# PSUM bank choice for the first batch's first half of attention keys, across TensorE, ScalarE and VectorE

A Trainium2 kernel in raw Bass, reviewed for correctness before it was run.

## The reference

~~~python
import numpy as np
import jax
import jax.numpy as jnp
def _softmax(x, axis=-1):
    return jax.nn.softmax(x, axis=axis)
def _gelu(x):
    return jax.nn.gelu(x, approximate=True)
def _silu(x):
    return jax.nn.silu(x)
def _sigmoid(x):
    return jax.nn.sigmoid(x)
def _layernorm(x, axis=-1, eps=1e-05):
    m = jnp.mean(x, axis=axis, keepdims=True)
    v = jnp.var(x, axis=axis, keepdims=True)
    return (x - m) / jnp.sqrt(v + eps)
def _scatter_add(tgt, idx, src, axis=0):
    return tgt.at[idx].add(src)
def _segment_sum(src, seg, n):
    return jax.ops.segment_sum(src, seg, n)
kernel_name = 'mk_decoder_preln_d1_seqx_r4_a886c4'
def setup_inputs(seed: int=0):
    np.random.seed(seed)
    _w = jnp.asarray
    def _rec_inputs():
        import jax
        import jax.numpy as jnp
        _rk = jax.random.key(seed)
        x = 7.22e-05 + 1 * jax.random.normal(jax.random.fold_in(_rk, 1), (4, 1024, 256), jnp.float32)
        _lenS = 1024 - jax.random.randint(jax.random.fold_in(_rk, 7), (4,), 0, max(1, 1024 // 4) + 1, jnp.int32)
        _lenS2 = 77 - jax.random.randint(jax.random.fold_in(_rk, 8), (4,), 0, max(1, 77 // 4) + 1, jnp.int32)
        _ctx_1024P = jax.random.normal(jax.random.fold_in(_rk, 11), (4, 16, 256), jnp.float32)
        _ctx_1024c = jax.random.dirichlet(jax.random.fold_in(_rk, 511), 0.3 * jnp.ones((16,), jnp.float32), (4, 77))
        _ctx_1024t = jnp.einsum('bsk,bkd->bsd', _ctx_1024c, _ctx_1024P)
        _ctx_1024t = _ctx_1024t * jax.lax.rsqrt(jnp.mean(jnp.square(_ctx_1024t)) + 1e-12) * 0.953939
        ctx_1024 = 0.00191187 + 0.999416 * (_ctx_1024t + 0.3 * jax.random.normal(jax.random.fold_in(_rk, 611), (4, 77, 256), jnp.float32))
        return (x, ctx_1024)
    x, ctx_1024 = _rec_inputs()
    def _L0_attn_setup():
        import jax, jax.numpy as jnp
        import numpy as np
        B, T, D, R = (4, 512, 256, 64)
        key = jax.random.key(seed)
        ks = jax.random.split(key, 13)
        x = jax.random.normal(ks[0], (B, T, D), jnp.float32)
        WQ = jax.random.normal(ks[1], (D, D), jnp.float32) * 0.02
        WK = jax.random.normal(ks[2], (D, D), jnp.float32) * 0.02
        WO = jax.random.normal(ks[3], (D, D), jnp.float32) * 0.02
        Winv = jnp.eye(D, dtype=jnp.float32) + 0.01 * jax.random.normal(ks[4], (D, D), jnp.float32)
        U_b = jax.random.normal(ks[5], (D, R), jnp.float32) * 0.02
        V_b = jax.random.normal(ks[6], (D, R), jnp.float32) * 0.02
        W_b = jax.random.normal(ks[7], (D, R), jnp.float32) * 0.02
        bias_b = jnp.zeros((D,), jnp.float32)
        U_t = jax.random.normal(ks[8], (D, R), jnp.float32) * 0.02
        V_t = jax.random.normal(ks[9], (D, R), jnp.float32) * 0.02
        W_t = jax.random.normal(ks[10], (D, R), jnp.float32) * 0.02
        X_t = jax.random.normal(ks[11], (D, R), jnp.float32) * 0.02
        bias_t = jnp.zeros((D,), jnp.float32)
        alpha_bi = jnp.float32(0.5)
        alpha_tri = jnp.float32(0.5)
        return {'x': x, 'WQ': WQ, 'WK': WK, 'WO': WO, 'Winv': Winv, 'U_b': U_b, 'V_b': V_b, 'W_b': W_b, 'bias_b': bias_b, 'U_t': U_t, 'V_t': V_t, 'W_t': W_t, 'X_t': X_t, 'bias_t': bias_t, 'alpha_bi': alpha_bi, 'alpha_tri': alpha_tri}
    _L0_attn_all = _L0_attn_setup()
    _L0_attn_in = {k: v for k, v in _L0_attn_all.items() if k in ('WQ', 'WK', 'WO', 'Winv', 'U_b', 'V_b', 'W_b', 'bias_b', 'U_t', 'V_t', 'W_t', 'X_t', 'bias_t', 'alpha_bi', 'alpha_tri')}
    del _L0_attn_all
    def _L0_xattn_setup():
        import jax, jax.numpy as jnp
        import numpy as np
        EPS = 1e-06
        def _rmsnorm(x, w, eps=EPS):
            x32 = x.astype(jnp.float32)
            var = jnp.mean(x32 * x32, axis=-1, keepdims=True)
            return (x32 * jax.lax.rsqrt(var + eps)).astype(x.dtype) * w
        key = jax.random.key(seed)
        ks = jax.random.split(key, 6)
        B, S, K, H = (4, 512, 64, 256)
        return {'hidden_states': jax.random.normal(ks[0], (B, S, H), jnp.float32), 'memory_state': jax.random.normal(ks[1], (B, K, H), jnp.float32), 'q_w': jax.random.normal(ks[2], (H, H), jnp.float32) * (1.0 / np.sqrt(H)), 'k_w': jax.random.normal(ks[3], (H, H), jnp.float32) * (1.0 / np.sqrt(H)), 'norm_w': jnp.ones((H,), jnp.float32), 'gate_w': jax.random.normal(ks[4], (H, H), jnp.float32) * 0.02, 'gate_b': jnp.zeros((H,), jnp.float32)}
    _L0_xattn_all = _L0_xattn_setup()
    _L0_xattn_in = {k: v for k, v in _L0_xattn_all.items() if k in ('q_w', 'k_w', 'norm_w', 'gate_w', 'gate_b')}
    del _L0_xattn_all
    def _L0_ffn_setup():
        import jax, jax.numpy as jnp
        import numpy as np
        BLOCK = 16
        _GRID = jnp.array([0.0, 0.5, 1.0, 1.5, 2.0, 3.0, 4.0, 6.0], dtype=jnp.float32)
        _MID = jnp.array([0.25, 0.75, 1.25, 1.75, 2.5, 3.5, 5.0], dtype=jnp.float32)
        def fp4_quant_dequant(x):
            shape = x.shape
            xb = x.reshape(shape[:-1] + (shape[-1] // BLOCK, BLOCK))
            scale = jnp.max(jnp.abs(xb), axis=-1, keepdims=True) / 6.0
            scale = jnp.maximum(scale, jnp.float32(1e-12))
            xn = xb / scale
            idx = jnp.searchsorted(_MID, jnp.abs(xn))
            q = _GRID[idx] * jnp.sign(xn) * scale
            return q.reshape(shape)
        def fp4_linear(x, w):
            xq = fp4_quant_dequant(x)
            wq = fp4_quant_dequant(w)
            return jnp.einsum('bsk,nk->bsn', xq, wq)
        key = jax.random.key(seed)
        k1, k2, k3, k4 = jax.random.split(key, 4)
        H, I = (256, 704)
        x = jax.random.normal(k1, (4, 1024, H), dtype=jnp.float32)
        w_gate = jax.random.normal(k2, (I, H), dtype=jnp.float32) * 0.02
        w_up = jax.random.normal(k3, (I, H), dtype=jnp.float32) * 0.02
        w_down = jax.random.normal(k4, (H, I), dtype=jnp.float32) * 0.02
        return {'x': x, 'w_gate': w_gate, 'w_up': w_up, 'w_down': w_down}
    _L0_ffn_all = _L0_ffn_setup()
    _L0_ffn_in = {k: v for k, v in _L0_ffn_all.items() if k in ('w_gate', 'w_up', 'w_down')}
    del _L0_ffn_all
    return {'x': x, 'ctx_1024': ctx_1024, 'L0_attn_WQ': _L0_attn_in['WQ'], 'L0_attn_WK': _L0_attn_in['WK'], 'L0_attn_WO': _L0_attn_in['WO'], 'L0_attn_Winv': _L0_attn_in['Winv'], 'L0_attn_U_b': _L0_attn_in['U_b'], 'L0_attn_V_b': _L0_attn_in['V_b'], 'L0_attn_W_b': _L0_attn_in['W_b'], 'L0_attn_bias_b': _L0_attn_in['bias_b'], 'L0_attn_U_t': _L0_attn_in['U_t'], 'L0_attn_V_t': _L0_attn_in['V_t'], 'L0_attn_W_t': _L0_attn_in['W_t'], 'L0_attn_X_t': _L0_attn_in['X_t'], 'L0_attn_bias_t': _L0_attn_in['bias_t'], 'L0_attn_alpha_bi': _L0_attn_in['alpha_bi'], 'L0_attn_alpha_tri': _L0_attn_in['alpha_tri'], 'L0_xattn_q_w': _L0_xattn_in['q_w'], 'L0_xattn_k_w': _L0_xattn_in['k_w'], 'L0_xattn_norm_w': _L0_xattn_in['norm_w'], 'L0_xattn_gate_w': _L0_xattn_in['gate_w'], 'L0_xattn_gate_b': _L0_xattn_in['gate_b'], 'L0_ffn_w_gate': _L0_ffn_in['w_gate'], 'L0_ffn_w_up': _L0_ffn_in['w_up'], 'L0_ffn_w_down': _L0_ffn_in['w_down']}
def reference(x, ctx_1024, L0_attn_WQ, L0_attn_WK, L0_attn_WO, L0_attn_Winv, L0_attn_U_b, L0_attn_V_b, L0_attn_W_b, L0_attn_bias_b, L0_attn_U_t, L0_attn_V_t, L0_attn_W_t, L0_attn_X_t, L0_attn_bias_t, L0_attn_alpha_bi, L0_attn_alpha_tri, L0_xattn_q_w, L0_xattn_k_w, L0_xattn_norm_w, L0_xattn_gate_w, L0_xattn_gate_b, L0_ffn_w_gate, L0_ffn_w_up, L0_ffn_w_down):
    import jax
    import jax.numpy as jnp
    def _L0_attn_ref(x, WQ, WK, WO, Winv, U_b, V_b, W_b, bias_b, U_t, V_t, W_t, X_t, bias_t, alpha_bi, alpha_tri):
        import jax, jax.numpy as jnp
        import numpy as np
        B, T, D, R = (4, 512, 256, 64)
        Tlen = x.shape[1]
        Q = x @ WQ.T
        K = x @ WK.T
        invQ = Q @ Winv.T
        invK = K @ Winv.T
        counts = jnp.arange(1, Tlen + 1, dtype=x.dtype)[None, :, None]
        z = jnp.cumsum(x, axis=1) / counts
        fwd_r = Q @ V_b * jnp.cumsum(K @ W_b, axis=1)
        inv_r = jnp.cumsum(invK @ V_b, axis=1) * (invQ @ W_b)
        tri_r = Q @ V_t * jnp.cumsum(K @ W_t, axis=1) * (z @ X_t)
        sum_fwd = fwd_r @ U_b.T + counts * bias_b
        sum_inv = inv_r @ U_b.T + counts * bias_b
        sum_tri = tri_r @ U_t.T + counts * bias_t
        out = (sum_fwd + alpha_bi * sum_inv + alpha_tri * sum_tri) / counts
        return out @ WO.T
    def _L0_xattn_ref(hidden_states, memory_state, q_w, k_w, norm_w, gate_w, gate_b):
        import jax, jax.numpy as jnp
        import numpy as np
        EPS = 1e-06
        def _rmsnorm(x, w, eps=EPS):
            x32 = x.astype(jnp.float32)
            var = jnp.mean(x32 * x32, axis=-1, keepdims=True)
            return (x32 * jax.lax.rsqrt(var + eps)).astype(x.dtype) * w
        B, S, H = hidden_states.shape
        K = memory_state.shape[1]
        scale = 1.0 / np.sqrt(H)
        normed = _rmsnorm(hidden_states, norm_w)
        v_pool = jnp.concatenate([normed, memory_state], axis=1)
        q = jnp.einsum('bsh,oh->bso', normed, q_w)
        k = jnp.einsum('bth,oh->bto', v_pool, k_w)
        logits = jnp.einsum('bsd,btd->bst', q, k) * scale
        local = jnp.tril(jnp.ones((S, S), bool))
        mask = jnp.concatenate([local, jnp.ones((S, K), bool)], axis=1)
        logits = jnp.where(mask[None], logits, -jnp.inf)
        attn = jax.nn.softmax(logits, axis=-1)
        h_tilde = jnp.einsum('bst,bth->bsh', attn, v_pool)
        alpha = jax.nn.sigmoid(jnp.einsum('bsh,oh->bso', hidden_states, gate_w) + gate_b)
        return (1.0 - alpha) * hidden_states + alpha * h_tilde
    def _L0_ffn_ref(x, w_gate, w_up, w_down):
        import jax, jax.numpy as jnp
        import numpy as np
        BLOCK = 16
        _GRID = jnp.array([0.0, 0.5, 1.0, 1.5, 2.0, 3.0, 4.0, 6.0], dtype=jnp.float32)
        _MID = jnp.array([0.25, 0.75, 1.25, 1.75, 2.5, 3.5, 5.0], dtype=jnp.float32)
        def fp4_quant_dequant(x):
            shape = x.shape
            xb = x.reshape(shape[:-1] + (shape[-1] // BLOCK, BLOCK))
            scale = jnp.max(jnp.abs(xb), axis=-1, keepdims=True) / 6.0
            scale = jnp.maximum(scale, jnp.float32(1e-12))
            xn = xb / scale
            idx = jnp.searchsorted(_MID, jnp.abs(xn))
            q = _GRID[idx] * jnp.sign(xn) * scale
            return q.reshape(shape)
        def fp4_linear(x, w):
            xq = fp4_quant_dequant(x)
            wq = fp4_quant_dequant(w)
            return jnp.einsum('bsk,nk->bsn', xq, wq)
        gate = fp4_linear(x, w_gate)
        y = fp4_linear(x, w_up)
        h = jax.nn.silu(gate) * y
        return fp4_linear(h, w_down)
    x = x + _L0_attn_ref(_layernorm(x, axis=-1), L0_attn_WQ, L0_attn_WK, L0_attn_WO, L0_attn_Winv, L0_attn_U_b, L0_attn_V_b, L0_attn_W_b, L0_attn_bias_b, L0_attn_U_t, L0_attn_V_t, L0_attn_W_t, L0_attn_X_t, L0_attn_bias_t, L0_attn_alpha_bi, L0_attn_alpha_tri)
    x = x + _L0_xattn_ref(_layernorm(x, axis=-1), ctx_1024, L0_xattn_q_w, L0_xattn_k_w, L0_xattn_norm_w, L0_xattn_gate_w, L0_xattn_gate_b)
    x = x + _L0_ffn_ref(_layernorm(x, axis=-1), L0_ffn_w_gate, L0_ffn_w_up, L0_ffn_w_down)
    return x
_drawn_inputs = setup_inputs
def setup_inputs(seed=0):
    import zlib
    import numpy as np
    out = dict(_drawn_inputs(seed))
    spreads = {'L0_attn_bias_b': (0.0, 0.8),
     'L0_attn_bias_t': (0.0, 2.0),
     'L0_xattn_norm_w': (1.0, 0.6),
     'L0_xattn_gate_b': (0.0, 2.0)}
    factors = {'L0_attn_WQ': 8.0,
     'L0_attn_WK': 8.0,
     'L0_attn_Winv': 8.0,
     'L0_attn_U_b': 8.0,
     'L0_attn_V_b': 8.0,
     'L0_attn_W_b': 8.0,
     'L0_attn_U_t': 24.212,
     'L0_attn_V_t': 28.387,
     'L0_attn_W_t': 24.876,
     'L0_attn_X_t': 24.214,
     'L0_ffn_w_gate': 12.703,
     'L0_ffn_w_up': 11.451,
     'L0_ffn_w_down': 11.289,
     'ctx_1024': 8.0,
     'L0_xattn_q_w': 8.0,
     'L0_xattn_k_w': 8.0,
     'L0_xattn_gate_w': 8.0}
    for name, (base, spread) in spreads.items():
        noise = np.random.default_rng([zlib.crc32(name.encode()), seed]).standard_normal(out[name].shape)
        drawn = base * np.exp(spread * noise) if base else spread * noise
        out[name] = jnp.asarray(drawn.astype(out[name].dtype))
    for name, factor in factors.items():
        out[name] = (out[name] * factor).astype(out[name].dtype)
    return out
~~~

## The kernel before

This version failed with a data race:

~~~text
PsumBankConflict: PSUM bank conflict (core 0): PE WRITE(ps) and the earlier Activation READ(ps) both use PSUM bank 1, partitions 0-31, and nothing orders them: the earlier instruction is Activation instruction #40 and engine PE is only synchronized with Activation instructions through #38. Two engines may not access one 2048-byte PSUM bank within the same 32-partition quadrant at the same time, reads included and whether or not their bytes overlap (here partitions 0-127 on Activation and 0-127 on PE): the bank is one single-ported RAM per partition and the hardware does not arbitrate. On trn2 the NEFF runs to completion and NRT reports TRAINIUM_NC_ERROR_TYPE_PSUM_COLLISION (NRT_EXEC_COMPLETED_WITH_ERR, code 1004), a colliding read can return corrupted data and a colliding Activation or DVE write is mostly dropped; measured for every pairing of a PE write, an Activation read or write and a DVE read or write in one block, clean across quadrants and across banks. Order the two with a semaphore wait, or put them on different banks. (neuron-cc's scheduler fences such pairs, in a pass concourse does not run; Tile serializes the accesses to each PSUM bank.)
Prior Instruction I-1008 : ACT Activation out=[dt.float32@ctx_keys_set+308:[[616, 128], [1, 308]]] in=[dt.float32@ps_set+512:[[4096, 128], [1, 308]], 0, 1, 0] func=ActivationFunctionType.Copy  update:S[prep_copies]++1
[cut]
~~~

Parts that the change does not touch are left out, as marked.

~~~python
from contextlib import ExitStack
import concourse.bass as bass
from concourse import mybir
F32 = mybir.dt.float32
F32R = mybir.dt.float32r
BF16 = mybir.dt.bfloat16
I32 = mybir.dt.int32
ALU = mybir.AluOpType
ACT = mybir.ActivationFunctionType
AX = mybir.AxisListType
P = 128
LN_EPS = 1e-5
RMS_EPS = 1e-6
QBLOCK = 16
FP4_TOP = 6.0
SCALE_FLOOR = 1e-12
TIE_DOWN = 1.0 + 2.0 ** -22
TIE_LESS = 1.0 - 2.0 ** -22
EXPONENT_BITS = 0x7F800000
ROUNDER = 1.5 * 2.0 ** 22
GRID_SLOPE = (0.17 * 2.0 ** 22) ** 0.5
GRID_FLOOR = 1.3 * 2.0 ** 22
MASKED = -1.0e30
START = 1
RAW_PIECES = 5
WARM_UP = (12, 7)
FIRST_WARM = 3
FIRST_LOGITS = (2, 3)
def decoder_layer(nc, x, ctx_in, WQ, WK, WO, Winv, U_b, V_b, W_b, bias_b, U_t, V_t, W_t, X_t, bias_t,
                  alpha_bi, alpha_tri, q_w, k_w, norm_w, gate_w, gate_b, w_gate, w_up, w_down, out):
    B, S, D = x.shape
    C = ctx_in.shape[1]
    R = U_b.shape[1]
    I = w_gate.shape[0]
    KD = D // P
    TPB = S // P
    NT = B * TPB
    HALF = TPB // 2
    HTOK = HALF * P
    KI = -(-I // P)
    ILAST = I - (KI - 1) * P
    CHUNKS = [(lo, min(2 * P, I - lo)) for lo in range(0, I, 2 * P)]
    NCH = len(CHUNKS)
    XB = D // QBLOCK
    HB = I // QBLOCK
    CTX0 = P - C
    PAD = C % 2
    OWN = PAD + C
    SCALE = float(D) ** -0.5
    assert D == 2 * P and HTOK == 512 and R == 64 and C <= P and NCH == 3 and I % QBLOCK == 0
    chunks = [[list(range(c, min(c + 4, i + 2))) for c in range(0, i + 2, 4)] for i in range(TPB)]
    chunk0 = [sum(len(c) for c in chunks[:i]) for i in range(TPB + 1)]
    CPB = chunk0[TPB]
    NT_BANK = (0, 1, 6, 7)
    KEYS_BANK = (1, 6)
    FIRST_GATES = [[], [], [], [], [4, 5], [], [6, 7], [], [], []]
    GATES = [[0, 1], [2, 3], [], [], [4, 5], [], [6, 7], [], [], []]
    with ExitStack() as ctx:
        def sb(name, shape, dt=F32):
            return ctx.enter_context(nc.sbuf_tensor(name, shape, dt))
        def sem(name):
            return ctx.enter_context(nc.semaphore(name))
# ... lines 63 to 85 left out
        X = sb("X", [P, NT, D])
# ... lines 87 to 89 left out
        shift1 = sb("shift1", [P, TPB])
        xn_sums = sb("xn_sums", [P, HALF * D + 2 * HTOK])
        xn = xn_sums[:, 0:HALF * D].rearrange("p (t d) -> p t d", t=HALF)
        scan_keys = xn_sums[:, HALF * D:HALF * D + HTOK]
        scan_rest = xn_sums[:, HALF * D + HTOK:HALF * D + 2 * HTOK]
        fwd_tri = sb("fwd_tri", [P, HTOK])
        inv_z = sb("inv_z", [P, HTOK])
        ranks = sb("ranks", [P, S])
        st2 = sb("st2", [P, HALF, 6])
# ... lines 99 to 101 left out
        nT_h, nT_l = (sb(n, [P, KD, S], F32R) for n in ("nT_h", "nT_l"))
        keys_h, keys_l = (sb(n, [P, KD, OWN + S], F32R) for n in ("keys_h", "keys_l"))
        V = sb("V", [P, TPB, D])
        hid = sb("hid", [P, TPB, D])
# ... lines 106 to 120 left out
        RAW = 2 * KI * D + KD * I
        RPB = RAW // B
        RBLK = RPB // QBLOCK
        raw = early[:, :, :].rearrange("p a n -> p (a n)")
        wg_r = raw[:, 0:KI * D].rearrange("p (a n) -> p a n", a=KI)
        wu_r = raw[:, KI * D:2 * KI * D].rearrange("p (a n) -> p a n", a=KI)
        wd_r = raw[:, 2 * KI * D:RAW].rearrange("p (a n) -> p a n", a=KD)
        assert RAW <= 9 * KD * D and RPB % QBLOCK == 0 and RAW % B == 0
        wm = sb("wm", [P, RPB])
        wsc = sb("wsc", [P, 4, RBLK])
        parts = sb("parts", [P, 4 * KD * I], F32R)
        wgu_h, wgu_l = (parts[:, t * 2 * KD * I:(t + 1) * 2 * KD * I].rearrange("p (k n) -> p k n", k=KD) for t in range(2))
        def wgu_pieces(w, t):
            k, s_ = t % KD, t // KD
            whole, (lo, width) = 2 * CHUNKS[-1][0], CHUNKS[-1]
            return (w[:, k, 0:whole].rearrange("p (c s n) -> p c s n", c=NCH - 1, s=2)[:, :, s_, :],
                    w[:, k, whole + s_ * width:whole + (s_ + 1) * width])
        xq_parts = sb("xq_parts", [P, 4 * KD * P], F32R)
        xq_h, xq_l = (xq_parts[:, t * 2 * KD * P:(t + 1) * 2 * KD * P].rearrange("p (u k n) -> p u k n", u=2, k=KD)
                      for t in range(2))
        def rooms(t, *widths):
            at, pieces = 0, []
            for w_ in widths:
                pieces.append(t[:, at:at + KD * w_].rearrange("p (k n) -> p k n", k=KD))
                at += KD * w_
            assert at <= t.shape[1]
            return pieces
        xnT_h, xnT_l, proj_h, proj_l, att_h, att_l = rooms(parts, HTOK, HTOK, 7 * R, 7 * R, D, D)
        gwT_h, gwT_l = rooms(xq_parts, D, D)
        xn1 = hid[:, HALF:TPB, :]
        xnT1_h, xnT1_l = (t[:, :, :].rearrange("p k n -> p (k n)")[:, 0:KD * HTOK].rearrange("p (k n) -> p k n", k=KD)
                          for t in (keys_h, keys_l))
        FIRST_NT_BANK = (2, 3)
        prob_flat = prob[:, :, :].rearrange("p a n -> p (a n)")
        rkq, ub2, ut, xt, ctxT = rooms(prob_flat, 6 * R, 2 * R, R, R, B * C)
        rkq_g = rkq.rearrange("p k (g n) -> p k g n", g=2)
        def is_first(b):
            return isinstance(b, int) and b == 0
        def over(t, *shape):
            size, f = 1, t
            for n_ in shape:
                size *= n_
            if len(t.shape) == 3:
                f = t[:, :, :].rearrange("p a n -> p (a n)")
            elif len(t.shape) == 4:
                f = t[:, :, :, :].rearrange("p a b n -> p (a b n)")
            f = f[:, 0:size]
            return f if len(shape) == 1 else f.rearrange("p (a n) -> p a n", a=shape[0])
        wdT_h, wdT_l = (t[:, :, :].rearrange("p k n -> p (k n)")[:, 0:KI * D].rearrange("p (a n) -> p a n", a=KI)
                        for t in (keys_h, keys_l))
        sg, hh, hy = (over(prob, 3, I)[:, k, :] for k in range(3))
        hmag, ht = (over(probT, 2, I)[:, k, :] for k in range(2))
        hq_wide = over(probT, 2 * I + KI * P)[:, 2 * I:2 * I + KI * P]
        hq = hq_wide[:, 0:I]
        hsq, hm = (hmag.bitcast(BF16)[:, k * I:(k + 1) * I] for k in range(2))
        xh0, xh1, xy, xmag = (nrm[:, k, :] for k in range(4))
        xsq, xm = (xmag.bitcast(BF16)[:, k * D:(k + 1) * D] for k in range(2))
        xq = dmix[:, 2, :]
        down_out = gz[:, 0, :]
        xh = (xh0, xh1)
        nT_h_flat, nT_l_flat = (t[:, :, :].rearrange("p k n -> p (k n)") for t in (nT_h, nT_l))
        hqT_h = [nT_h_flat[:, u * KI * P:(u + 1) * KI * P] for u in range(2)]
        hqT_l = [nT_l_flat[:, u * KI * P:(u + 1) * KI * P] for u in range(2)]
        assert KI == 6 and 2 * KI * P <= KD * S and 2 * ILAST == P
        LAST = NT - 1
        HALVES = (slice(0, 3 * P), slice(3 * P, I))
        end_flat = V[:, :, :].rearrange("p t d -> p (t d)")
        end_ht, end_hq = end_flat[:, 0:I], end_flat[:, I:I + KI * P]
        end_mags = nrm[:, HALF:TPB, :].rearrange("p t d -> p (t d)").bitcast(BF16)
        end_sq, end_m = end_mags[:, 0:I], end_mags[:, I:2 * I]
        def scales_of(t, c):
            return t[:, c.start // QBLOCK:c.stop // QBLOCK]
        xs = sb("xs", [P, 4, XB])
        ps = ctx.enter_context(nc.psum_tensor("ps", [P, 8, 512], F32))
        flat = ps[:, :, :].rearrange("p b n -> p (b n)")
        x_peak, x_inv = (ps[:, 3, k * XB:(k + 1) * XB] for k in range(2))
        h_peak, h_inv, h_scale0, h_scale1 = (ps[:, 3, 2 * XB + k * HB:2 * XB + (k + 1) * HB] for k in range(4))
# ... lines 198 to 242 left out
        s_keys_made = sem("keys_made")
        s_keys_h = sem("keys_h")
        s_keys_l = sem("keys_l")
        s_ctx_keys_h = sem("ctx_keys_h")
        s_ctx_keys_l = sem("ctx_keys_l")
# ... lines 248 to 306 left out
        NORM_PARTS = (slice(0, NT - 2 * TPB), slice(NT - 2 * TPB, NT - TPB), slice(NT - TPB, NT - HALF), slice(NT - HALF, NT))
        x_v = x.rearrange("b (t p) d -> b p t d", p=P)
        out_v = out.rearrange("b (t p) d -> (b t) p d", p=P)
        def rows(w):
            return w.rearrange("(j p) n -> p j n", p=P)
        def pairs_of(t):
            return t.rearrange("p (g n) -> p g n", g=2)
        def bilinear_sums(m):
            return pairs_of(ps[:, m, 0:6 * R])[:, :, 0:2 * R]
        def trilinear_sums(m):
            return pairs_of(ps[:, m, 0:6 * R])[:, :, 2 * R:3 * R]
        block = ctx.enter_context(nc.Block())
        @block.sync
# ... lines 320 to 353 left out
        def _(pool):
# ... lines 355 to 447 left out
            def raw_by_blocks(b, row):
                for blocks, _, part in raw_pieces(b):
                    blk = part.rearrange("p (b k) -> p b k", k=QBLOCK)
                    last = g.tensor_tensor(blk, blk, wsc[:, row, blocks].unsqueeze(2).broadcast_to(
                        [P, RBLK // RAW_PIECES, QBLOCK]), ALU.mult)
                return last
            def raw_with_rounder(b, op):
                for _, cols, part in raw_pieces(b):
                    last = g.tensor_tensor(part, part, wm[:, cols], op)
                return last
            def raw_scaled(b):
                wait_apart(0, s_raw_scales, b + 1)
# ... lines 460 to 473 left out
            def batch(b, more, ahead=False):
                if not is_first(b):
                    sum_half(b, 0)
                values_half(b, 1)
                base_tiles(b, (0, 1))
                if is_first(b):
                    rstd_half(3, 1)
                base_tiles(b, (2, 3))
# ... lines 482 to 551 left out
                round_h(n)
            with pool.Fori(4, TPB - 1) as n:
                step(n)
            rstd3_part(2)
            with pool.Fori(TPB - 1, TPB + 1) as n:
                step(n)
            rstd3_part(3)
            with pool.Fori(TPB + 1, NT - 3) as n:
                step(n)
            for n in range(NT - 3, NT - 1):
                add_down(n - 4)
                round_h(n)
            add_down(LAST - 4)
            c = HALVES[1]
            pool.wait_ge(s_hmag, LAST + 2)
            g.tensor_tensor(end_ht[:, c], hy[:, c], end_m[:, c], ALU.add).then_inc(s_end_added, 1)
            pool.wait_ge(s_end_added, 1)
            g.tensor_tensor(end_ht[:, c], end_ht[:, c], end_m[:, c], ALU.subtract).then_inc(s_end_rounded, 1)
            add_down(LAST - 3)
            add_down(LAST - 2)
        @block.scalar
        def _(act):
            a = nc.scalar
            for s_ in (s_exp, s_probT, s_down_copied):
                a.sem_inc(s_, START)
            def xnT_half(q, h):
                for j in range(2):
                    act.wait_ge(s_xn_turned, q * 2 + (j + 1))
                    act.wait_ge(s_proj, q * 4)
                    a.activation(xnT_h[:, :, j * 2 * P:(j + 1) * 2 * P],
                                 ps[:, 6 + j, :].rearrange("p (k n) -> p k n", k=KD), ACT.Copy).then_inc(s_xnT_h, 1)
            def nT_pair(b, j, banks=NT_BANK):
                act.wait_ge(s_nrm_turned, START + b * 4 + (j + 1))
                a.activation(nT_h[:, :, j * 2 * P:(j + 1) * 2 * P],
                             ps[:, banks[j], :].rearrange("p (k n) -> p k n", k=KD), ACT.Copy).then_inc(s_nT_h, 1)
            def keys_half(b, h):
                for m in range(KD):
                    act.wait_ge(s_keys_made, b * 4 + (h * 2 + m + 1))
                    a.activation(keys_h[:, m, OWN + h * HTOK:OWN + (h + 1) * HTOK], ps[:, KEYS_BANK[h] + m, :],
                                 ACT.Copy).then_inc(s_keys_h, 1)
            def ctx_keys_batch(b):
                act.wait_ge(s_nrm_turned, START + b * 4 + 1)
                carry()
                a.activation(keys_h[:, :, PAD:OWN], ctx_keys[:, :, bass.ds(b * C, C)], ACT.Copy).then_inc(s_ctx_keys_h, 1)
            carried = [0]
            def carry():
                k = carried[0]
                a.activation(act_carrier[:, k:k + 1], powers[:, 0, 0:1], ACT.Copy)
                carried[0] += 1
            def xn_half(b, q, h):
                act.wait_ge(s_rstd1, q + 1)
                act.wait_ge(s_xn_turned, q * 2)
                carry()
                for i in range(h * HALF, (h + 1) * HALF):
                    last = a.activation(xn[:, i % HALF, :], X[:, b * TPB + i, :], ACT.Identity,
                                        bias=shift1[:, i:i + 1], scale=rstd1[:, i:i + 1])
                last.then_inc(s_xn, 1)
            def norm2_tiles(b, lo, hi):
                if is_first(b) and lo == HALF:
                    act.wait_ge(s_factors, 2)
                    carry()
                for i in range(lo, hi):
                    last = a.activation(nrm[:, i, :], X[:, b * TPB + i, :], ACT.Identity, bias=sm[:, 10, i:i + 1],
                                        scale=sm[:, 7, i:i + 1])
                return last
            def norm2_half(b, h):
                q = b * 2 + h
                act.wait_ge(s_factors, q + 1)
                if not (isinstance(b, int) and b == 0):
                    act.wait_ge(s_nrm_turned, START + q * 2 - 2)
                    act.wait_ge(s_V, START + q - 1)
                carry()
                norm2_tiles(b, h * HALF, (h + 1) * HALF).then_inc(s_nrm, 1)
            def hid_half(b, h):
                q = b * 2 + h
                act.wait_ge(s_hid_factors, q + 1)
                if not (isinstance(b, int) and b == 0):
# ... lines 629 to 641 left out
            def exp_tile(b, i):
# ... lines 643 to 646 left out
                L = (i + 2) * P
# ... lines 648 to 708 left out
            def batch(b, more, ahead=False):
                for i in range(TPB + 2):
                    if is_first(b) and i == 1:
                        norm2_tiles(b, HALF, HALF + 2)
                    if i < TPB:
                        exp_tile(b, i)
                    if is_first(b) and i == 0:
                        gate_tile(b, 0)
                    if is_first(b) and i == 1:
                        norm2_tiles(b, HALF + 2, TPB).then_inc(s_nrm, 1)
                    if is_first(b) and i == 2:
                        gate_tile(b, 1)
                    if 1 <= i <= TPB:
                        turn_tile(b, i - 1)
                    if more and i in (2, 5):
                        xnT_half(b * 2 + (2 + i // 5), i // 5)
                    if i == (1 if is_first(b) else 0):
                        nT_pair(b, 2)
                        nT_pair(b, 3)
                    if not more and i == 2:
                        w_high(0)
                    if not more and i == 6:
                        x_high(0, 0, 6)
                        x_high(1, 1, 7)
                    for t in FIRST_GATES[i] if is_first(b) else GATES[i]:
                        gate_tile(b, t)
                    if i == 1 and not is_first(b):
                        keys_half(b, 1)
                    if i == (3 if more else 2):
                        hid_half(b, 1)
                    if more:
                        if is_first(b) and i == 2:
                            xn_half(b + 1, 2, 0)
                            keys_half(b, 1)
                            gate_tile(b, 2)
                            gate_tile(b, 3)
                        if i in (1, 4) and not (is_first(b) and i == 1):
                            xn_half(b + 1, b * 2 + (2 + i // 4), i // 4)
                        if i == 6:
# ... lines 748 to 784 left out
            for h in range(2):
                act.wait_ge(s_inv_spread, h + 1)
                a.activation(inv_row[R:2 * R, h * HTOK:(h + 1) * HTOK], ps[R:2 * R, 4 + h, :], ACT.Copy).then_inc(s_inv_row, 1)
            act.wait_ge(prep_mm, 3)
            a.activation(woT, ps[:, 2, :].rearrange("p (j n) -> p j n", j=KD), ACT.Copy).then_inc(prep_ev, 1)
# ... lines 790 to 810 left out
            for m in range(KD):
                a.activation(att_w[:, m, :], att_wT[:, m, :], ACT.Copy, scale=norm_col[:, m:m + 1])
                last = a.activation(att_h[:, m, :], att_wT[:, m, :], ACT.Copy, scale=norm_col[:, m:m + 1])
            last.then_inc(s_att_w, 1)
            norm2_half(0, 0)
# ... lines 816 to 822 left out
            if PAD:
                a.activation(keys_h[:, :, 0:PAD], ctx_keys[:, :, 0:PAD], ACT.Copy)
            a.activation(keys_h[:, :, PAD:OWN], ctx_keys[:, :, 0:C], ACT.Copy).then_inc(s_ctx_keys_h, 1)
            hid_half(0, 0)
            keys_half(0, 0)
# ... lines 828 to 896 left out
        def _(pe):
            mm = nc.tensor.matmul
            turn = nc.tensor.transpose
            def mm_parts(o, weights, moving, start, stop, **kw):
                (wh, wl), (mh, ml) = weights, moving
                mm(o, wh, mh, start=start, stop=False, **kw)
                mm(o, wh, ml, start=False, stop=False, **kw)
                return mm(o, wl, mh, start=False, stop=stop, **kw)
            for s_ in (s_pv, s_nrm_turned, s_down):
                nc.tensor.sem_inc(s_, START)
# ... lines 907 to 969 left out
            def turn_xn(b, q, h, source=xn, bank=6):
# ... lines 971 to 975 left out
                elif not isinstance(q, int) or q:
                    pe.wait_ge(s_keys_l, q * 2)
                for j in range(2):
                    for k in range(KD):
# ... lines 980 to 982 left out
                    last.then_inc(s_xn_turned, 1)
            def proj_tiles(q, ts, banks=(6, 7, 6, 7), xT=(xnT_h, xnT_l)):
                for t in ts:
                    if t == 0:
                        pe.wait_ge(s_xnT_l, q * 2 + 2)
                    if t >= 2 and banks[0] == banks[2]:
                        pe.wait_ge(s_proj_used, q * 4 + (t - 1))
                    m = R if t == 3 else P
                    for k in range(KD):
                        c = slice(t * P, t * P + m)
                        last = mm_parts(ps[0:m, banks[t], :], (proj_h[:, k, c], proj_l[:, k, c]),
                                        (xT[0][:, k, :], xT[1][:, k, :]), start=(k == 0), stop=(k == KD - 1))
                    last.then_inc(s_proj, 1)
            def y_half(b, h):
                pe.wait_ge(s_tri, b * 2 + (h + 1))
                if h == 0:
                    pe.wait_ge(s_proj_used, b * 8 + 4)
                else:
                    pe.wait_ge(s_proj_used, b * 8 + 8)
                for i in range(h * HALF, (h + 1) * HALF):
                    c = slice(i * P, (i + 1) * P)
                    o = ps[:, 6 + i % HALF // 2, (i % 2) * D:(i % 2 + 1) * D]
                    mm(o, ranks[:, c], out_w[:], start=True, stop=True).then_inc(s_y, 1)
            def turn_nrm(b, j, banks=NT_BANK):
                pe.wait_ge(s_nrm, b * 2 + (j // 2 + 1))
                if j == 0:
                    pe.wait_ge(s_exp, START + b * TPB)
                for k in range(KD):
                    for t in range(2):
                        last = turn(ps[:, banks[j], (k * 2 + t) * P:(k * 2 + t + 1) * P],
                                    nrm[:, j * 2 + t, k * P:(k + 1) * P], ident[:])
                last.then_inc(s_nrm_turned, 1)
            def keys_products(b, h):
                pe.wait_ge(s_nT_l, b * 4 + (h * 2 + 2))
                t = slice(h * HTOK, (h + 1) * HTOK)
                for m in range(KD):
                    c = slice(m * P, (m + 1) * P)
                    for k in range(KD):
                        last = mm_parts(ps[:, KEYS_BANK[h] + m, :], (att_h[:, k, c], att_l[:, k, c]),
                                        (nT_h[:, k, t], nT_l[:, k, t]), start=(k == 0), stop=(k == KD - 1))
                    last.then_inc(s_keys_made, 1)
            def gate_tile(b, i):
                if i >= 2 and i % 2 == 0:
                    pe.wait_ge(s_gz, b * TPB + i)
                c = slice(i * P, (i + 1) * P)
                for k in range(KD):
                    last = mm_parts(ps[:, 2, (i % 2) * D:(i % 2 + 1) * D], (nT_h[:, k, c], nT_l[:, k, c]),
                                    (gwT_h[:, k, :], gwT_l[:, k, :]), start=(k == 0), stop=(k == KD - 1))
                last.then_inc(s_gate, 1)
            def logits_tile(b, i):
                if i == 0:
                    pe.wait_ge(s_keys_l, b * 4 + 2)
                    pe.wait_ge(s_ctx_keys_l, b + 1)
                else:
                    pe.wait_ge(s_exp, START + b * TPB + i)
                if i == HALF:
                    pe.wait_ge(s_keys_l, b * 4 + 4)
                if i == TPB - 1:
                    pe.wait_ge(s_gz, b * TPB + TPB)
                q = slice(i * P, (i + 1) * P)
                L = (i + 2) * P
                for lo in [v for v in (CTX0 - PAD, 512, 1024) if v < L]:
                    hi = min(L, (lo // 512 + 1) * 512)
                    diag = hi == L
                    t = slice(lo - CTX0 + PAD, hi - CTX0 + PAD)
                    for k in range(KD):
                        last = mm_parts(flat[:, lo:hi], (nT_h[:, k, q], nT_l[:, k, q]), (keys_h[:, k, t], keys_l[:, k, t]),
                                        start=(k == 0), stop=(k == KD - 1 and not diag), skip_group_check=diag)
                    if diag:
                        last = mm(flat[:, L - P:L], ident16[:], causal[:], start=False, stop=True,
                                  skip_group_check=True)
                last.then_inc(s_logits, 1)
            def turn_tile(b, i, which=(0, 1, 2)):
                pe.wait_ge(s_exp, START + b * TPB + (i + 1))
                for c, blocks in enumerate(chunks[i]):
                    k = chunk0[i] + c
                    if c not in which:
# ... lines 1060 to 1079 left out
            def turn_w(t):
                src, k = (wg_r, wu_r)[t // KD], t % KD
                pe.wait_ge(s_raw_quant, 2 if t < KD else 3)
                if t == 0:
                    pe.wait_ge(s_keys_l, B * 4)
                else:
                    pe.wait_ge(s_w_l, t)
# ... lines 1087 to 1121 left out
            def gate_up(n, u, c, first=False):
# ... lines 1123 to 1127 left out
                for k in range(KD):
                    last = mm_parts(ps[:, c, 0:2 * width], (xq_h[:, u, k, :], xq_l[:, u, k, :]),
                                    (wgu_h[:, k, cols], wgu_l[:, k, cols]), start=(k == 0), stop=(k == KD - 1))
                last.then_inc(s_gate_up, 1)
            def batch(b, more, ahead=False):
                for i in range(TPB + 2):
                    if i < TPB and not (is_first(b) and i in FIRST_LOGITS):
                        logits_tile(b, i)
                    if is_first(b) and i == 0:
                        keep_warm(FIRST_WARM, 4)
                    if more and i == 5:
                        y_half(b + 1, 0)
                    if not more and i == TPB:
# ... lines 1141 to 1146 left out
                        turn_wd(1)
                    elif 1 <= i <= TPB and not (is_first(b) and i == 2):
                        turn_tile(b, i - 1)
                    if more:
# ... lines 1151 to 1158 left out
                    if i == 0:
                        if not is_first(b):
                            turn_nrm(b, 2)
                            turn_nrm(b, 3)
                    if not (i == 0 and is_first(b)):
                        for t in GATES[i]:
                            gate_tile(b, t)
                    if i == 1 and is_first(b):
                        logits_tile(b, 2)
                        turn_tile(b, 1)
                        turn_nrm(b, 2)
                        turn_nrm(b, 3)
                    if i == 1 and not is_first(b):
                        keys_products(b, 1)
                    if more and i == 6:
# ... lines 1174 to 1182 left out
                    if i >= 2:
                        pv_tile(b, i - 2)
                    if i == 2 and is_first(b):
                        keys_products(b, 1)
                        logits_tile(b, 3)
# ... lines 1188 to 1252 left out
            def down(n, u, bank=7):
# ... lines 1254 to 1258 left out
                for k in range(KI - 1):
                    c = slice(k * P, (k + 1) * P)
                    mm_parts(ps[:, bank, 0:D], (hqT_h[u][:, c], hqT_l[u][:, c]),
                             (wdT_h[:, k, :], wdT_l[:, k, :]), start=(k == 0), stop=False)
                c = slice((KI - 1) * P, KI * P)
# ... lines 1264 to 1303 left out
        def _(ve):
            v = nc.vector
            for s_ in (s_mix1, s_out_ready):
                v.sem_inc(s_, START)
            carried = [0]
            def wait_apart(sem_, value):
                ve.wait_ge(sem_, value)
                v.memset(carrier[:, carried[0]:carried[0] + 1], 0.0)
                carried[0] += 1
            def norm1_half(b, q, h):
                wait_apart(x_in[h], b * 16 + 16)
                if not isinstance(b, int) or b:
                    wait_apart(s_rstd1, q - 1)
                c0 = h * HALF
                for i in range(c0, c0 + HALF):
                    last = v.bn_stats(st[:, i, :], X[:, b * TPB + i, :])
                last.then_inc(s_stats1, 1)
                wait_apart(s_stats1, q + 1)
                for i in range(c0, c0 + HALF):
                    last = v.bn_aggr(mv[:, i, :], st[:, i, :])
                last.then_inc(s_mean_var1, 1)
            def low(o, whole, high):
                return v.tensor_tensor(o, whole, high.bitcast(F32), ALU.subtract)
            def xnT_low(q):
                for j in range(2):
                    c = slice(j * 2 * P, (j + 1) * 2 * P)
                    ve.wait_ge(s_xnT_h, q * 2 + (j + 1))
                    low(xnT_l[:, :, c], ps[:, 6 + j, :].rearrange("p (k n) -> p k n", k=KD),
                        xnT_h[:, :, c]).then_inc(s_xnT_l, 1)
            def nT_low(b, pairs, banks=NT_BANK):
                for j in pairs:
                    c = slice(j * 2 * P, (j + 1) * 2 * P)
                    ve.wait_ge(s_nT_h, b * 4 + (j + 1))
                    low(nT_l[:, :, c], ps[:, banks[j], :].rearrange("p (k n) -> p k n", k=KD),
                        nT_h[:, :, c]).then_inc(s_nT_l, 1)
            def keys_low(b, h):
                c = slice(OWN + h * HTOK, OWN + (h + 1) * HTOK)
                for m in range(KD):
                    ve.wait_ge(s_keys_h, b * 4 + (h * 2 + m + 1))
                    low(keys_l[:, m, c], ps[:, KEYS_BANK[h] + m, :], keys_h[:, m, c]).then_inc(s_keys_l, 1)
            def ctx_keys_low(b):
                ve.wait_ge(s_ctx_keys_h, b + 1)
                low(keys_l[:, :, PAD:OWN], ctx_keys[:, :, bass.ds(b * C, C)], keys_h[:, :, PAD:OWN]).then_inc(s_ctx_keys_l, 1)
            def scan(q, h, o, bank, k):
                ve.wait_ge(s_proj, q * 4 + k)
                start = o[:, HTOK - 1:HTOK] if h else 0.0
                v.tensor_tensor_scan(o[:, :], ones[:].broadcast_to([P, HTOK]), ps[:, bank, :], start, ALU.mult,
                                     ALU.add).then_inc(s_proj_used, 1)
            def bi_half(b, q, h, bank=6):
                scan(q, h, scan_keys, bank, 1)
                ve.wait_ge(s_proj, q * 4 + 2)
                ve.wait_ge(s_proj_used, q * 4 + 1)
                v.tensor_tensor(fwd_tri[:], scan_keys[:], ps[:, bank + 1, :], ALU.mult).then_inc(s_proj_used, 1)
            def tri_half(b, q, h, bank=6):
                c = slice(h * HTOK, (h + 1) * HTOK)
                scan(q, h, scan_rest, bank, 3)
                ve.wait_ge(s_proj_used, q * 4 + 3)
                v.tensor_tensor(inv_z[R:2 * R, :], scan_rest[R:2 * R, :], inv_row[R:2 * R, c], ALU.mult).then_inc(s_zE, 1)
                ve.wait_ge(s_proj, q * 4 + 4)
                v.scalar_tensor_tensor(inv_z[0:R, :], scan_rest[0:R, :], alphas[0:R, 0:1], ps[0:R, bank + 1, :], ALU.mult,
                                       ALU.mult).then_inc(s_proj_used, 1)
                ve.wait_ge(s_proj_used, q * 4 + 4)
                ve.wait_ge(s_y, b * TPB)
                v.tensor_tensor(ranks[0:R, c], fwd_tri[0:R, :], inv_z[0:R, :], ALU.add)
                ve.wait_ge(s_zE, q + 1)
                v.tensor_tensor(ranks[R:2 * R, c], fwd_tri[R:2 * R, :], inv_z[R:2 * R, :], ALU.mult).then_inc(s_tri, 1)
            def x1_half(b, h):
                x1_sums(b, h)
                x1_stats(b, h)
                x1_mean_var(b, h)
            def x1_sums(b, h):
                q = b * 2 + h
                ve.wait_ge(s_biased, q + 1)
                for i in range(h * HALF, (h + 1) * HALF):
                    n = b * TPB + i
                    ve.wait_ge(s_y, b * TPB + (i // 2 * 2 + 2))
                    v.scalar_tensor_tensor(X[:, n, :], ps[:, 6 + i % HALF // 2, (i % 2) * D:(i % 2 + 1) * D], inv_count[:, i:i + 1], X[:, n, :],
                                           ALU.mult, ALU.add).then_inc(s_x1, 1)
# ... lines 1382 to 1441 left out
            def w_low(t):
                ve.wait_ge(s_w_h, t + 1)
                for lo, turned, hi in zip(wgu_pieces(wgu_l, t), turned_w, wgu_pieces(wgu_h, t)):
                    last = low(lo, turned, hi)
                last.then_inc(s_w_l, 1)
            def wd_low(t):
                ve.wait_ge(s_w_h, 2 * KD + (t + 1))
                bank = (6, 7, 7)[t]
                if t < 2:
                    last = low(wdT_l[:, 2 * t:2 * t + 2, :], ps[:, bank, :].rearrange("p (a n) -> p a n", a=2),
                               wdT_h[:, 2 * t:2 * t + 2, :])
                else:
                    low(wdT_l[:, KI - 2, :], ps[:, bank, 0:D], wdT_h[:, KI - 2, :])
                    last = low(wdT_h[ILAST:P, KI - 1, :], ps[ILAST:P, bank, D:2 * D], wdT_h[ILAST:P, KI - 1, :])
                last.then_inc(s_w_l, 1)
            def shift3(part):
# ... lines 1458 to 1463 left out
            XSTEPS, HSTEPS = 3, 3
# ... lines 1465 to 1517 left out
            def hT_low(n, u):
                ve.wait_ge(s_hqT, n + 1)
                low(hqT_l[u], flat[:, 5 * 512:5 * 512 + KI * P], hqT_h[u]).then_inc(s_hqT_l, 1)
            def step(n, u, done=4, left=3):
                ahead = left >= 3
# ... lines 1523 to 1543 left out
            def batch(b, more, ahead=False):
                for i in range(TPB + 2):
                    if 1 <= i < TPB and not (is_first(b) and i in FIRST_LOGITS):
                        max_tile(b, i)
                    if more:
# ... lines 1549 to 1558 left out
                        if i == TPB + 1:
                            max_tile(b + 1, 0)
                    if is_first(b) and i == 1:
                        norm1_half(1, 2, 0)
                        gate_tile(b, 2)
                        max_tile(b, 2)
                        v.memset(wg_r[:, KI - 1, :], 0.0)
                        v.memset(wu_r[:, KI - 1, :], 0.0).then_inc(s_pad_cleared, 1)
                    if is_first(b) and i == 2:
                        gate_tile(b, 3)
                        norm1_half(1, 3, 1)
                        keys_low(b, 1)
                        max_tile(b, 3)
                    if not (is_first(b) and i == 1):
                        for t in GATES[i]:
                            gate_tile(b, t)
                    if i == (1 if is_first(b) else 0):
                        nT_low(b, (2, 3))
                    if not more and i == 1:
                        shift3(0)
                    if i == 1 and not is_first(b):
                        keys_low(b, 1)
                    if more:
# ... lines 1582 to 1627 left out
            for m in range(KD):
                low(pairs_of(proj_l[:, m, 0:4 * R]), bilinear_sums(m), pairs_of(proj_h[:, m, 0:4 * R]))
                low(pairs_of(proj_l[:, m, 3 * R:7 * R])[:, :, R:2 * R], trilinear_sums(m),
                    pairs_of(proj_h[:, m, 3 * R:7 * R])[:, :, R:2 * R])
            low(proj_l[:, :, 5 * R:6 * R], xt[:], proj_h[:, :, 5 * R:6 * R]).then_inc(prep_v, 1)
            xnT_low(0)
            ve.wait_ge(w_in[2], 16 * 7)
# ... lines 1635 to 1641 left out
            for j in range(2):
                c = slice(j * 2 * P, (j + 1) * 2 * P)
                ve.wait_ge(s_xnT_h, 2 + (j + 1))
                low(xnT1_l[:, :, c], ps[:, j, :].rearrange("p (k n) -> p k n", k=KD), xnT1_h[:, :, c]).then_inc(s_xnT_l, 1)
            x1_half(0, 0)
            ve.wait_ge(prep_mm, 7)
# ... lines 1648 to 1652 left out
            ve.wait_ge(prep_ev, 5)
            low(gwT_l, ps[:, 2, :].rearrange("p (j n) -> p j n", j=KD), gwT_h).then_inc(prep_v, 1)
            bi_half(0, 1, 1, 0)
            tri_half(0, 1, 1, 4)
            nT_low(0, (0, 1), FIRST_NT_BANK)
            ve.wait_ge(s_att_w, 1)
            low(att_l, att_w, att_h).then_inc(prep_v, 1)
            x1_sums(0, 1)
            ctx_keys_low(0)
            if PAD:
                low(keys_l[:, :, 0:PAD], ctx_keys[:, :, 0:PAD], keys_h[:, :, 0:PAD])
            x1_stats(0, 1)
            keys_low(0, 0)
# ... lines 1666 to 1734 left out
            for k in range(2):
                ve.wait_ge(s_hqT, LAST + 1 + k)
                low(hqT_l[1][:, k * 3 * P:(k + 1) * 3 * P], ps[:, k, 0:3 * P],
                    hqT_h[1][:, k * 3 * P:(k + 1) * 3 * P]).then_inc(s_hqT_l, 1)
            ve.wait_ge(s_out_ready, START + LAST - 1)
            last_sum(LAST - 1)
            last_sum(LAST, bank=2)
_INS = ['x', 'ctx_1024', 'L0_attn_WQ', 'L0_attn_WK', 'L0_attn_WO', 'L0_attn_Winv', 'L0_attn_U_b', 'L0_attn_V_b',
# ... lines 1743 to 1745 left out
def kernel(**inputs):
# ... lines 1747 to 1752 left out
    for name in _INS:
# ... lines 1754 to 1757 left out
        args.append(nc.dram_tensor(f"in_{name}_dram", a.shape, _mybir.dt.from_np(a.dtype), kind="ExternalInput").ap())
    shape = tuple(inputs["x"].shape)
    args.append(nc.dram_tensor("out_0_dram", shape, _mybir.dt.float32, kind="ExternalOutput").ap())
    decoder_layer(nc, *args)
    r = _run(nc, [arrays], core_ids=[0])
    return r.results[0]["out_0_dram"]
~~~

## The change

The key products of batch 0, half 0 used PSUM banks 1 and 2, while ScalarE could still be copying the context keys out of bank 1. A helper, `keys_bank(b, h)`, moves that one half to banks 4 and 5, which the second-half projections have released by then. Every other batch and half keeps `KEYS_BANK`. The TensorE write, the ScalarE copy and the VectorE subtraction all use the same helper, so they agree on the bank.

~~~diff
--- before.py
+++ after.py
@@ -155,8 +155,10 @@
         rkq, ub2, ut, xt, ctxT = rooms(prob_flat, 6 * R, 2 * R, R, R, B * C)
         rkq_g = rkq.rearrange("p k (g n) -> p k g n", g=2)
         def is_first(b):
             return isinstance(b, int) and b == 0
+        def keys_bank(b, h):
+            return 4 if is_first(b) and h == 0 else KEYS_BANK[h]
         def over(t, *shape):
             size, f = 1, t
             for n_ in shape:
                 size *= n_
@@ -586,9 +588,9 @@
                              ps[:, banks[j], :].rearrange("p (k n) -> p k n", k=KD), ACT.Copy).then_inc(s_nT_h, 1)
             def keys_half(b, h):
                 for m in range(KD):
                     act.wait_ge(s_keys_made, b * 4 + (h * 2 + m + 1))
-                    a.activation(keys_h[:, m, OWN + h * HTOK:OWN + (h + 1) * HTOK], ps[:, KEYS_BANK[h] + m, :],
+                    a.activation(keys_h[:, m, OWN + h * HTOK:OWN + (h + 1) * HTOK], ps[:, keys_bank(b, h) + m, :],
                                  ACT.Copy).then_inc(s_keys_h, 1)
             def ctx_keys_batch(b):
                 act.wait_ge(s_nrm_turned, START + b * 4 + 1)
                 carry()
@@ -1017,9 +1019,9 @@
                 t = slice(h * HTOK, (h + 1) * HTOK)
                 for m in range(KD):
                     c = slice(m * P, (m + 1) * P)
                     for k in range(KD):
-                        last = mm_parts(ps[:, KEYS_BANK[h] + m, :], (att_h[:, k, c], att_l[:, k, c]),
+                        last = mm_parts(ps[:, keys_bank(b, h) + m, :], (att_h[:, k, c], att_l[:, k, c]),
                                         (nT_h[:, k, t], nT_l[:, k, t]), start=(k == 0), stop=(k == KD - 1))
                     last.then_inc(s_keys_made, 1)
             def gate_tile(b, i):
                 if i >= 2 and i % 2 == 0:
@@ -1339,9 +1341,9 @@
             def keys_low(b, h):
                 c = slice(OWN + h * HTOK, OWN + (h + 1) * HTOK)
                 for m in range(KD):
                     ve.wait_ge(s_keys_h, b * 4 + (h * 2 + m + 1))
-                    low(keys_l[:, m, c], ps[:, KEYS_BANK[h] + m, :], keys_h[:, m, c]).then_inc(s_keys_l, 1)
+                    low(keys_l[:, m, c], ps[:, keys_bank(b, h) + m, :], keys_h[:, m, c]).then_inc(s_keys_l, 1)
             def ctx_keys_low(b):
                 ve.wait_ge(s_ctx_keys_h, b + 1)
                 low(keys_l[:, :, PAD:OWN], ctx_keys[:, :, bass.ds(b * C, C)], keys_h[:, :, PAD:OWN]).then_inc(s_ctx_keys_l, 1)
             def scan(q, h, o, bank, k):
~~~

## The check

The check is the build for the chip, then a run in the instruction-level simulator with its race detector on. The run must end, and the outputs must be finite and agree with the reference within bounds. The ways it can end:

A. it passes
B. a data race: two accesses to the same memory (SBUF, PSUM or DRAM) that nothing orders, a PSUM bank conflict among them
C. a semaphore race: a wait that different increments can meet, or an increment or clear that is not ordered with a wait and can change what the wait sees
D. deadlock or hang: instructions wait on each other for ever, whether the build finds the cycle, the simulator stops, or the run times out
E. NaN or inf turns up in an output or on the way
F. wrong values: finite, but they differ from the reference by more than the check allows
G. a read of memory that was never written or still holds another tile's data, or an access out of bounds
H. the build refuses the kernel: no space, an operand or instruction that the hardware rules do not allow, or a check of the builder such as low-precision accumulation
I. the chip stops the program with an error

## The review, before the run

**The reported conflict.** ScalarE #40 copies 308 columns (4 × 77) of bank 1 into `ctx_keys`. The old `keys_products(0, 0)` wrote banks 1 and 2 after waiting only on `s_nT_l`. The PSUM page of the Trainium skill counts any two engines on one bank and quadrant as a collision, so a different bank is a valid cure.

**Banks 4 and 5, earlier users.** VectorE reads them in `tri_half(0, 1, 1, 4)`. That call precedes `nT_low(0, (0, 1), FIRST_NT_BANK)` in VectorE order, and `keys_products(0, 0)` waits for `s_nT_l` ≥ 2, so those reads are done. ScalarE's `inv_row` copies of `ps[R:2 * R, 4 + h, :]` come far earlier. Safe.

**Banks 4 and 5, readers and next writer.**
- `keys_half` waits on `s_keys_made` 1 and 2, and `keys_low` waits on `s_keys_h` 1 and 2.
- `logits_tile(0, 0)` waits for `s_keys_l` ≥ 2 before `keep_warm(FIRST_WARM, 4)`.
- `turn_tile(0, 0)` follows in TensorE order and also waits on `s_exp`.
- Hidden setup lines could hold another bank-4 write, but no visible line does.

**Banks 0 and 1.** The next visible writers are the logits tiles. They follow `s_ctx_keys_l` ≥ 1, which follows ScalarE's context copies. Safe.

**Selection.** All three changed sites pass the same `(b, h)`. `keys_bank(0, 1)` is still 6, and batch 1 is not first. Full 512-column groups with `start=(k == 0)` leave no stale accumulation. Counts, shapes and numerics are unchanged.

**Beyond the old stopping point.** The old run stopped in setup, so its report says nothing about the first batch's steady code. ScalarE's `batch(0, more=True)` deserves the least trust.

At i = 2 the order on ScalarE is:
1. `exp_tile(0, 2)`, `gate_tile(0, 1)`, `turn_tile(0, 1)`.
2. `if more and i in (2, 5): xnT_half(b * 2 + (2 + i // 5), i // 5)`, which is `xnT_half(2, 0)`.
3. Only afterwards, under `if is_first(b) and i == 2`, `xn_half(b + 1, 2, 0)` and `keys_half(b, 1)`.

`xnT_half(2, 0)` waits for `s_xn_turned` ≥ 2·2 + 1 = 5. `turn_xn` adds two per call (the increment sits in `for j in range(2)`), so q = 0 and q = 1 give 4. The fifth increment needs `turn_xn` for q = 2.

That call has two needs:
- It needs the `xn` tile for q = 2. The only visible producer is `xn_half(1, 2, 0)`, which is step 3 on the same in-order engine. The i = 1 call is switched off by `not (is_first(b) and i == 1)`.
- Through `pe.wait_ge(s_keys_l, q * 2)` it needs `s_keys_l` ≥ 4, hence `keys_low(0, 1)`, hence `s_keys_h` ≥ 4 from `keys_half(0, 1)`, also in step 3.

ScalarE therefore waits for a transpose of data it has not yet written, and for keys it has not yet copied. In later batches `keys_half` and `xn_half` run at i = 1, so the same `xnT_half` at i = 2 is satisfied. Only the first batch delays the producers to i = 2 without delaying the consumer.

No visible initial credit rescues it: the START lists shown are `s_exp, s_probT, s_down_copied`; `s_pv, s_nrm_turned, s_down`; and `s_mix1, s_out_ready`.

VectorE then stops at `keys_low(0, 1)`. TensorE stops at `turn_xn` or soon after, and the rest follow.

**What could change this.** A hidden race before that point would be reported first. If `batch` is never called with the integer 0, the first-batch branch is dead, but the first half-1 `norm2_tiles` calls live only there, so that is unlikely.

Chances: A 13%, B 11%, C 2%, D 68%, E 1%, F 2%, G 1%, H 1%, I 1%.

Forecast: D.

## The result

The version deadlocked.

~~~text
DeadlockException: Deadlock detected!
simulate(): machine quiescent with 11 timeline(s) still parked — deadlock:
  core 0 I-1056: parked on SemWait { wait: SyncWait { sync_type: semaphore, id: 124, ant_name: Some("xn_turned"), wait_mode: sem_ge_imm, wait_value: Some(5), wait_reg: None }, receive_overhead_ns: 4 }
  core 0 I-2539: parked on SemWait { wait: SyncWait { sync_type: semaphore, id: 123, ant_name: Some("xn"), wait_mode: sem_ge_imm, wait_value: Some(3), wait_reg: None }, receive_overhead_ns: 12 }
  core 0 I-255: parked on SemWait { wait: SyncWait { sync_type: semaphore, id: 159, ant_name: Some("th"), wait_mode: sem_ge_imm, wait_value: Some(4), wait_reg: None }, receive_overhead_ns: 35 }
  core 0 I-256: parked on DeviceAcquire { device: Engine { engine: Pool, component: WAIT_STAGE }, role: OTHER, parts: DeviceParts { mask: 65535, mode: 0 } }
  core 0 I-258: parked on DeviceAcquire { device: Engine { engine: Pool, component: WAIT_STAGE }, role: OTHER, parts: DeviceParts { mask: 65535, mode: 0 } }
  core 0 I-4820: parked on SemWait { wait: SyncWait { sync_type: semaphore, id: 152, ant_name: Some("keys_h"), wait_mode: sem_ge_imm, wait_value: Some(3), wait_reg: None }, receive_overhead_ns: 7 }
  core 0 I-4822: parked on DeviceAcquire { device: Engine { engine: DVE, component: WAIT_STAGE }, role: OTHER, parts: DeviceParts { mask: 65535, mode: 0 } }
  core 0 I-4824: parked on DeviceAcquire { device: Engine { engine: DVE, component: WAIT_STAGE }, role: OTHER, parts: DeviceParts { mask: 65535, mode: 0 } }
  core 0 I-4826: parked on DeviceAcquire { device: Engine { engine: DVE, component: WAIT_STAGE }, role: OTHER, parts: DeviceParts { mask: 65535, mode: 0 } }
  core 0 I-4829: parked on DeviceAcquire { device: Engine { engine: DVE, component: WAIT_STAGE }, role: OTHER, parts: DeviceParts { mask: 65535, mode: 0 } }
  core 0 I-6431: parked on SemWait { wait: SyncWait { sync_type: semaphore, id: 213, ant_name: Some("out_ready"), wait_mode: sem_ge_reg, wait_value: None, wait_reg: Some("SP_tmp_96") }, receive_overhead_ns: 0 }
  Core 0: ACT waits for PE, PE waits for ACT.
  The program has branches, so an instruction said to be still to come may never run.
  Core 0: ACT is stuck at I-1056 (EventSemaphore, just before kernel.py:583): xn_turned (Sem124) is 4 and must be >= 5. PE I-2543 (Matmult, kernel.py:983) would add 1, but comes 4 instructions after I-2539, where PE is stuck; 11 more instructions would add to it.
[cut]
~~~

## The repair

A later version passed the same check. Against the failing version:

~~~diff
--- before.py
+++ after.py
@@ -716,19 +716,19 @@
                         exp_tile(b, i)
                     if is_first(b) and i == 0:
                         gate_tile(b, 0)
                     if is_first(b) and i == 1:
                         norm2_tiles(b, HALF + 2, TPB).then_inc(s_nrm, 1)
                     if is_first(b) and i == 2:
                         gate_tile(b, 1)
                     if 1 <= i <= TPB:
                         turn_tile(b, i - 1)
-                    if more and i in (2, 5):
+                    if more and i in (2, 5) and not (is_first(b) and i == 2):
                         xnT_half(b * 2 + (2 + i // 5), i // 5)
                     if i == (1 if is_first(b) else 0):
                         nT_pair(b, 2)
                         nT_pair(b, 3)
                     if not more and i == 2:
                         w_high(0)
                     if not more and i == 6:
                         x_high(0, 0, 6)
                         x_high(1, 1, 7)
@@ -738,18 +738,19 @@
                         keys_half(b, 1)
                     if i == (3 if more else 2):
                         hid_half(b, 1)
                     if more:
                         if is_first(b) and i == 2:
                             xn_half(b + 1, 2, 0)
                             keys_half(b, 1)
                             gate_tile(b, 2)
                             gate_tile(b, 3)
+                            xnT_half(2, 0)
                         if i in (1, 4) and not (is_first(b) and i == 1):
                             xn_half(b + 1, b * 2 + (2 + i // 4), i // 4)
                         if i == 6:
                             norm2_half(b + 1, 0)
                             hid_half(b + 1, 0)
                         if i == TPB:
                             nT_pair(b + 1, 0)
                             nT_pair(b + 1, 1)
                             ctx_keys_batch(b + 1)
~~~

## Which parts matter

Each of these was run through the same check:

- only the part of the repair at lines 725 to 725 (from `if more and i in (2, 5):`) of the failing version: deadlocked, as before
- only the part of the repair at lines 747 to 747 (from `if i in (1, 4) and not (is_first(b) and i == 1):`) of the failing version: deadlocked, as before

## Why

**The fault.** In the first batch, ScalarE waits for transposed data whose source it writes only later in its own program.

At i = 2 of `batch(0, more)`, ScalarE's code order is:

1. `if more and i in (2, 5):` calls `xnT_half(b * 2 + (2 + i // 5), i // 5)`, which is `xnT_half(2, 0)`.
2. Further down, `if is_first(b) and i == 2:` calls `xn_half(b + 1, 2, 0)`, then `keys_half(b, 1)`.

The waiter comes first and the producer second, on one engine.

- `xnT_half(2, 0)` with j = 0 executes `act.wait_ge(s_xn_turned, q * 2 + (j + 1))`, which is 2·2 + 1 = 5.
- `turn_xn` adds two per call, so q = 0 and q = 1 leave 4. The tool agrees: "xn_turned (Sem124) is 4 and must be >= 5".
- The next add comes from TensorE I-2543, four instructions after I-2539. I-2539 is parked on `xn` ≥ 3.
- ScalarE's `xn_half(1, 2, 0)` would supply that third `xn`, and it lies behind the parked ScalarE wait.

Hence "ACT waits for PE, PE waits for ACT".

VectorE is parked on `keys_h` ≥ 3. That is `keys_low(0, 1)` with m = 0: 0·4 + 1·2 + 0 + 1 = 3. Its producer, `keys_half(0, 1)`, is also behind the ScalarE wait.

Later batches do not have this order. For them `if i in (1, 4) and not (is_first(b) and i == 1):` runs `xn_half` at i = 1, one trip before `xnT_half`. For batch 0 the `not` clause drops that call and the i = 2 block replaces it, but the consumer stayed where it was.

**The repair.** It has two parts, and the runs show that neither works alone.

- The guard `and not (is_first(b) and i == 2)` removes the early call. Alone it deadlocked. The printed lines suggest why, though that run's message is not shown. With no `xnT_half(2, 0)`, `s_xnT_h` stays at 4 and `xnT_low(2)` needs 5. `proj_tiles` for q = 2 needs `s_xnT_l` ≥ 6. The next `xnT_half`, q = 3, needs `s_proj` ≥ 12 while only 8 have been made.
- The added `xnT_half(2, 0)` after `gate_tile(b, 3)` puts the consumer behind its producer. Alone it deadlocked, since the early call is still met first.

Together they give one call for q = 2, so the `s_xnT_h` total is unchanged. `xn_half(1, 2, 0)` needs `s_xn_turned` ≥ 4, which already holds. This is a cure: the data dependency is kept and the order corrected.

**Not involved.** The `keys_bank` helper and its three uses do not touch these waits. The repair leaves them as they are and the repaired version passed, so the check found no fault with banks 4 and 5 there. The earlier version stopped at its bank conflict. Whether it would have deadlocked here next was not run, though the printed batch code is the same.

**Not settled.** The place of `turn_xn` for q = 2 in TensorE's program is left out. So is the `if` ahead of `elif not isinstance(q, int) or q:`. It is therefore unknown whether the `s_keys_l` wait would also have closed a cycle. What Pool's `th` ≥ 4 and SP's `out_ready` lack is not printed. They look like followers of the main cycle.

## On a chip

It would hang on a chip too. The Trainium skill's PSUM page calls ScalarE's queue strict FIFO, so `xn_half` cannot pass the earlier wait, and its page on debugging hangs names unsatisfiable semaphore waits as a cause of kernel hangs. No chip run is shown.

## The review in hindsight

The review was right in letter and in cause. The deciding step was to list ScalarE's calls at i = 2 in code order and put a number on the first wait: "`xnT_half(2, 0)` waits for `s_xn_turned` ≥ 2·2 + 1 = 5", against 4 from two `turn_xn` calls. It then found that the only visible producer, `xn_half(1, 2, 0)`, came later on the same engine. Comparing with later batches, where `xn_half` runs at i = 1, showed that only the first batch was mis-ordered. The tool printed the same 4 and 5, and VectorE stopped at `keys_low(0, 1)` as forecast.

It also looked past the edited lines, noting that the old run had stopped in setup and so proved nothing about the steady code.

One statement was too firm. It said the call needs `s_keys_l` ≥ 4 "Through `pe.wait_ge(s_keys_l, q * 2)`", but that line stands under an `elif` whose first condition is not printed. TensorE was parked on `xn`, so the run shows only the other need. The forecast did not depend on it.

## What to carry to other kernels

When a peeled first trip moves a producer to a later step, check that no wait for its result is left ahead of it, on the producer's own in-order engine first. Write that engine's calls for the trip in code order, with each wait value beside the count reached so far. A version that stopped early on a race says nothing about the code after that point. A misplaced call usually needs both its removal and its new place: here each half alone still deadlocked.
